# A change to a kernel

A Trainium2 kernel in raw Bass. Each change is traced through the code before it is run; then its result is given, and at the end why.

## The inputs

From the reference program:

~~~python
kernel_name = 'mk_seq_postln_d1_jaxref_r8_5f2a38'
_drawn_inputs = setup_inputs
def setup_inputs(seed: int=0):
    np.random.seed(seed)
    _w = jnp.asarray
    def _L0_attn_setup():
        import jax, jax.numpy as jnp
        import numpy as np
        import math
        B, L, D, H = (32, 64, 512, 32)
        HD = D // H
        key = jax.random.key(seed)
        ks = jax.random.split(key, 9)
        s = 1.0 / math.sqrt(D)
        return {'x': jax.random.normal(ks[0], (B, L, D), jnp.float32), 'Wq': jax.random.normal(ks[1], (D, D), jnp.float32) * s, 'bq': jax.random.normal(ks[2], (D,), jnp.float32) * s, 'Wk': jax.random.normal(ks[3], (D, D), jnp.float32) * s, 'bk': jax.random.normal(ks[4], (D,), jnp.float32) * s, 'Wv': jax.random.normal(ks[5], (D, D), jnp.float32) * s, 'bv': jax.random.normal(ks[6], (D,), jnp.float32) * s, 'Wo': jax.random.normal(ks[7], (D, D), jnp.float32) * s, 'bo': jax.random.normal(ks[8], (D,), jnp.float32) * s}
    _L0_attn_in = _L0_attn_setup()
    def _L0_ffn_setup():
        import jax, jax.numpy as jnp
        from jax import lax
        import numpy as np
        QMAX = 127.0
        key = jax.random.key(seed)
        k1, k2, k3, k4 = jax.random.split(key, 4)
        B, S, D_in, D_out = (4, 256, 512, 512)
        x = jax.random.normal(k1, (B, S, D_in), dtype=jnp.float32)
        weight_q = jax.random.randint(k2, (D_out, D_in), -127, 128, dtype=jnp.int32).astype(jnp.int8)
        weight_scale = (jax.random.uniform(k3, (D_out,), dtype=jnp.float32) + 0.5) * 0.01
        bias = jax.random.normal(k4, (D_out,), dtype=jnp.float32) * 0.02
        return {'x': x, 'weight_q': weight_q, 'weight_scale': weight_scale, 'bias': bias}
    _L0_ffn_in = _L0_ffn_setup()
    _d = {'L0_attn_x': _L0_attn_in['x'], 'L0_attn_Wq': _L0_attn_in['Wq'], 'L0_attn_bq': _L0_attn_in['bq'], 'L0_attn_Wk': _L0_attn_in['Wk'], 'L0_attn_bk': _L0_attn_in['bk'], 'L0_attn_Wv': _L0_attn_in['Wv'], 'L0_attn_bv': _L0_attn_in['bv'], 'L0_attn_Wo': _L0_attn_in['Wo'], 'L0_attn_bo': _L0_attn_in['bo'], 'L0_ffn_weight_q': _L0_ffn_in['weight_q'], 'L0_ffn_weight_scale': _L0_ffn_in['weight_scale'], 'L0_ffn_bias': _L0_ffn_in['bias']}
    _x0 = _d['L0_attn_x']
    _d['L0_attn_x'] = jax.random.normal(jax.random.fold_in(jax.random.key(seed), 1), (2, 512, 512), dtype=_x0.dtype)
    del _x0
    return _d
def setup_inputs(seed=0):
    import zlib
    import numpy as np
    out = dict(_drawn_inputs(seed))
    spreads = {}
    factors = {'L0_attn_bq': 6.112, 'L0_attn_bk': 64.0, 'L0_ffn_bias': 52.166}
    for name, (base, spread) in spreads.items():
        noise = np.random.default_rng([zlib.crc32(name.encode()), seed]).standard_normal(out[name].shape)
        drawn = base * np.exp(spread * noise) if base else spread * noise
        out[name] = jnp.asarray(drawn.astype(out[name].dtype))
    for name, factor in factors.items():
        out[name] = (out[name] * factor).astype(out[name].dtype)
    return out
~~~

## The kernel

This version passes the check below. Parts that the changes do not touch are left out, as marked.

~~~python
from contextlib import ExitStack
import concourse.bass as bass
from concourse import mybir
F32 = mybir.dt.float32
F32R = mybir.dt.float32r
BF16 = mybir.dt.bfloat16
I8 = mybir.dt.int8
I32 = mybir.dt.int32
ALU = mybir.AluOpType
ACT = mybir.ActivationFunctionType
AX = mybir.AxisListType
P = 128
B, L, D = 2, 512, 512
H, HD = 32, 16
KC = D // P
T = B * L
GH = 2
NG = H // GH
S4 = GH * B
GM = P // (GH * HD)
NB = 6
RB = NB * HD
RM = 3
UNITS = 6
V_BETWEEN = {0: 0, 2: 1, 4: 2}, {0: 3}
PV_BETWEEN = {1: 0, 2: 2, 3: 3, 5: 1}
LAST_BLOCK = 1
BIG = -3.0e38
MAGIC = 1.5 * 2.0 ** 23
KB = 1024
Q_HI, Q_MID, Q_LO = (3, 4, 5), (1, 2), (0,)
K_HI, K_MID, K_LO = (0, 2, 4), (1, 3), (5,)
def unit(u):
    return [(3, 0, 2, 512), (3, 2, 2, 512), (2, 0, 2, 384), (2, 2, 2, 384), (1, 0, 4, 256), (0, 0, 4, 128)][u]
def build(nc, xT, x, WqT, bq, WkT, bk, WvT, bv, WoT, bo, WfT, ws, fb, out):
    recips = nc.dram_tensor("recips", (KC, B, P // HD, L), F32, kind="Internal").ap()
    with ExitStack() as ctx:
        def at(name, shape, dt, offset):
            return nc.alloc_sbuf_tensor_at(name, shape, dt, offset=base + offset)
        def sem(name):
            return ctx.enter_context(nc.semaphore(name))
        base = -(-nc.sbuf_base // 32) * 32
        ctx.enter_context(nc.sbuf_tensor("arena", [P, 206 * 256], F32))
        slots_q = at("slots_q", [P, KC, NB, T], BF16, 0)
        slots_k = at("slots_k", [P, KC, NB, T], BF16, 48 * KB)
        v_all = at("v_all", [P, B * KC, D], F32, 96 * KB)
        w_hi, w_lo, x_hi, x_lo = [], [], [], []
        for w in range(2):
# ... lines 49 to 55 left out
        bias_q, bias_qs, bias_k = [at(f"bias{i}", [P, KC], F32, 192 * KB + 32 * i) for i in range(3)]
        bv_all = at("bv_all", [P, D], F32, 202 * KB)
        ring_at = (128, 136, 184, 112)
        qr = [at(f"qr{r}", [P, GH, T], BF16, ring_at[r] * KB) for r in range(4)]
        kr = [at(f"kr{r}", [P, GH, T], BF16, (ring_at[r] + 4) * KB) for r in range(4)]
        probs = [at(f"probs{r}", [P, S4 * 1280], F32, (144 + 20 * r) * KB) for r in range(2)]
        sums = at("sums", [P, KC, T // 16], F32, 200 * KB)
        pv_sb = at("pv_sb", [P, 4, L], F32, 192 * KB)
# ... lines 64 to 86 left out
        def sb(name, shape, dt):
            return ctx.enter_context(nc.sbuf_tensor(name, shape, dt))
# ... lines 89 to 95 left out
        slot = [ctx.enter_context(nc.psum_tensor(f"slot{i}", [P, 2, 512], F32)) for i in range(3)]
        pv = ctx.enter_context(nc.psum_tensor("pv", [P, 512], F32))
        mt = ctx.enter_context(nc.psum_tensor("mt", [P, 1024], BF16))
        banks = [slot[i // 2][:, i % 2, :] for i in range(6)] + [pv[:, :], mt[:, :].bitcast(F32)]
        raw_loaded = [sem(f"raw_loaded{i}") for i in range(4)]
        consts_loaded = sem("consts_loaded")
        hi_done, split_done = sem("hi_done"), sem("split_done")
        consts_done, bias_done = sem("consts_done"), sem("bias_done")
        proj_done, full_ready = sem("proj_done"), sem("full_ready")
        part_hi, part_rest, part_mid, parts_done = sem("part_hi"), sem("part_rest"), sem("part_mid"), sem("parts_done")
        copies_done, v_done = sem("copies_done"), sem("v_done")
        staged = [sem(f"staged{r}") for r in range(4)]
        rows_set = [sem(f"rows_set{r}") for r in range(4)]
        rings_ready, vring_ready, v_copied = sem("rings_ready"), sem("vring_ready"), sem("v_copied")
        s_ready, max_done, negsplit = sem("s_ready"), sem("max_done"), sem("negsplit")
        negstep = sem("negstep")
        mt_ready, mt_copied = sem("mt_ready"), sem("mt_copied")
        t_ready, exp_done, masked = sem("t_ready"), sem("exp_done"), sem("masked")
        pv_ready, pv_copied = sem("pv_ready"), sem("pv_copied")
        out_moved, sums_moved = [sem(f"out_moved{r}") for r in range(4)], sem("sums_moved")
        pool_step = sem("pool_step")
        recips_out, recips_in = sem("recips_out"), [sem(f"recips_in{m}") for m in range(KC)]
        apart = {"PE": sem("pe_apart"), "Pool": sem("pool_apart")}
        recip_done, attn_f_done, attn_hi_done, attn_done = (
            sem("recip_done"), sem("attn_f_done"), sem("attn_hi_done"), sem("attn_done"))
        wo_loaded, late_loaded, xb_loaded, scale_loaded = sem("wo_loaded"), sem("late_loaded"), sem("xb_loaded"), sem("scale_loaded")
        wo_hi_done, wo_done, wf_done, xb_done = sem("wo_hi_done"), sem("wo_done"), sem("wf_done"), sem("xb_done")
        y1_ready, z_done, mean_done, sqs_done, std_done = (
            sem("y1_ready"), sem("z_done"), sem("mean_done"), sem("sqs_done"), sem("std_done"))
        rstd_done, x1_done, amax_done, xs_done, rs_done = (
            sem("rstd_done"), sem("x1_done"), sem("amax_done"), sem("xs_done"), sem("rs_done"))
        qa_done, clip_done, xq_done, xqT_ready, xqT_done = (
            sem("qa_done"), sem("clip_done"), sem("xq_done"), sem("xqT_ready"), sem("xqT_done"))
        y2_ready, x1b_done, y_done, z2_done, mean2_done = (
            sem("y2_ready"), sem("x1b_done"), sem("y_done"), sem("z2_done"), sem("mean2_done"))
        sqs2_done, std2_done, rstd2_done, res_done = (
            sem("sqs2_done"), sem("std2_done"), sem("rstd2_done"), sem("res_done"))
        stored = [sem(f"stored{i}") for i in range(2)]
        block = ctx.enter_context(nc.Block())
        chunks = []
# ... lines 136 to 141 left out
        NC = len(chunks)
        EARLY = NC - KC
        def wait_pos(eng, s, v):
            if not isinstance(v, int) or v > 0:
                eng.wait_ge(s, v)
        def wait_apart(eng, *waits):
            for s, v in waits:
                wait_pos(eng, s, v)
            if any(not isinstance(v, int) for _, v in waits):
                eng.sem_inc(apart[eng.engine.name], 1)
        def rounds(eng, first, last, body):
            if LOOPS:
                with eng.Fori(first, last) as M:
                    for r in range(4):
                        body(4 * M + r, r, M)
            else:
                for M in range(first, last):
                    for r in range(4):
                        body(4 * M + r, r, M)
        @block.sync
        def _(sp):
            for c, (src, k, col, _, _) in enumerate(chunks):
# ... lines 164 to 166 left out
                if c == 5:
                    sp.dma_start(bias_q[:, :], bq).then_inc(consts_loaded, 16)
                    sp.dma_start(bias_k[:, :], bk).then_inc(consts_loaded, 16)
                    sp.dma_start(bv_all[:, :], bv.partition_broadcast(P)).then_inc(consts_loaded, 16)
            def stage(n, r, m):
                wait_pos(sp, t_ready, UNITS * (n - 3) if not isinstance(n, int) or n >= 4 else 0)
                for hh in range(GH):
                    p0 = (GH * r + hh) * HD
                    sp.dma_start(qr[r][0:RB, hh, :], slots_q[p0:p0 + HD, m, :, :]).then_inc(staged[r], 16)
                    sp.dma_start(kr[r][0:RB, hh, :], slots_k[p0:p0 + HD, m, :, :]).then_inc(staged[r], 16)
            def set_rows(n, r):
                sp.wait_ge(mt_copied, n + 1)
                sp.dma_start(qr[r][RB:RB + RM, :, :], negrows[:, :]).then_inc(rows_set[r], 16)
            def move_out(n, r, m):
                sp.wait_ge(pv_copied, n + 1)
                if r == 3:
                    for hh, p in ((0, 0), (1, 3 * HD)):
                        sp.dma_start(sums[64 * hh:64 * hh + 64, m, :], pv_sb[p:P:64, :, :]).then_inc(sums_moved, 16)
                for b in range(B):
                    p = 2 * GH * HD * b + HD
                    sp.dma_start(outsum[32 * r:32 * r + 32, m, 0, b * L:(b + 1) * L],
                                 pv_sb[p:p + GH * HD, r, :]).then_inc(out_moved[r], 16)
            def send(m0, m1):
                sp.wait_ge(recip_done, m1)
                for m in range(m0, m1):
                    for hh in range(GH):
                        sp.dma_start(recips[m].rearrange("b (r hh) q -> hh (b r) q", hh=GH)[hh],
                                     sums[64 * hh:64 * hh + 64, m, :]).then_inc(recips_out, 16)
            def spread(m0, m1):
                sp.wait_ge(recips_out, 32 * m1)
                for m in range(m0, m1):
                    for b in range(B):
                        sp.dma_start(outsum[:, m, 1, b * L:(b + 1) * L],
                                     recips[m, b].unsqueeze(1).broadcast_to([P // HD, HD, L])).then_inc(recips_in[m], 16)
            for s in (*out_moved, sums_moved):
                sp.sem_inc(s, 16)
            sp.wait_ge(parts_done, 13)
            sp.wait_ge(copies_done, 13)
            sp.wait_ge(proj_done, 16)
            stage(0, 0, 0)
            stage(1, 1, 0)
            sp.wait_ge(parts_done, 16)
            sp.wait_ge(copies_done, 16)
            stage(2, 2, 0)
            set_rows(0, 0)
            sp.wait_ge(v_done, 8)
            stage(3, 3, 0)
            set_rows(1, 1)
            stage(4, 0, 1)
            set_rows(2, 2)
            move_out(0, 0, 0)
            def step(k, r, M):
                stage(k + 1, (r + 1) % 4, M + (1 if r == 3 else 0))
                set_rows(k - 1, (r + 3) % 4)
                move_out(k - 3, (r + 1) % 4, M if r == 3 else M - 1)
            rounds(sp, 1, NG // 4 - 1, step)
            for r in range(4):
                k = NG - 4 + r
                if r < 3:
                    stage(k + 1, r + 1, KC - 1)
# ... lines 227 to 241 left out
            move_out(NG - 3, 1, KC - 1)
            sp.wait_ge(v_copied, NG)
            sp.dma_start(xb[:, :, :], x.rearrange("(t p) n -> p t n", p=P)).then_inc(xb_loaded, 16)
            move_out(NG - 2, 2, KC - 1)
# ... lines 246 to 256 left out
        def _(pe):
            first_chunk = {0: lambda k: 2 * k + 2, 1: lambda k: 9 + k, 2: lambda k: 13 + k, 3: lambda k: 13 + k,
                           4: lambda k: 17 + k}
            def project(blk, k, t, dst):
                mat, b = blk // 2, blk % 2
                c = slice(t * P, (t + 1) * P)
                for n, (wa, xa) in enumerate(((w_hi, x_hi), (w_lo, x_hi), (w_hi, x_lo))):
                    if mat < 2:
                        lhsT, rhs = wa[mat % 2][:, k, c], xa[b][:, k, :]
                    else:
                        lhsT, rhs = xa[b][:, k, c], wa[mat % 2][:, k, :]
                    mm = nc.tensor.matmul(dst, lhsT, rhs, start=(k == 0 and n == 0), stop=(k == KC - 1 and n == 2))
                if k == KC - 1:
                    mm.then_inc(proj_done, 1)
            for blk in range(3):
                for k in range(KC):
                    pe.wait_ge(split_done, first_chunk[blk](k))
                    for t in range(4):
                        if k == 0 and blk == 2:
                            pe.wait_ge(full_ready, t + 1)
                        project(blk, k, t, banks[4 * (blk % 2) + t])
            for blk in (3, 4):
                pe.wait_ge(split_done, first_chunk[blk](KC - 1))
                for t in range(4):
                    pe.wait_ge(full_ready, 4 * (blk - 2) + t + 1)
                    for k in range(KC):
                        project(blk, k, t, banks[4 * (blk % 2) + t])
            def project_v(t):
                if t < 2:
                    pe.wait_ge(full_ready, 15 + t)
                else:
                    pe.wait_ge(v_done, 4 + t - 1)
                for k in range(KC):
                    project(5, k, t, banks[6 + t % 2])
            def scores(k, r, u, peeled):
                i, s0, ns, width = unit(u)
                if u == 0:
                    pe.wait_ge(staged[r], 64 * ((k // 4 if isinstance(k, int) else 0) + 1) if isinstance(k, int) else 16 * (k - r) + 64)
                if peeled:
                    wait_pos(pe, max_done, UNITS * k + u - 2)
                wait_pos(pe, exp_done, UNITS * (k - 2) + u - 1 if not isinstance(k, int) or k >= 2 else 0)
                dst = slot[(2 * u) % 3]
                for n in range(ns):
                    s = s0 + n
                    hh, b = s // B, s % B
                    o = dst[:, n, :] if ns == 2 else dst[:, n * width // 512, (n * width) % 512:(n * width) % 512 + width]
                    nc.tensor.matmul(o[:, 0:width], qr[r][0:RB, hh, b * L + i * P:b * L + (i + 1) * P],
                                     kr[r][0:RB, hh, b * L:b * L + width], start=True, stop=False)
                    mm = nc.tensor.matmul(o[:, width - P:width], ident[:, :], mask[:, :], start=False, stop=True)
                mm.then_inc(s_ready, 1)
            def scores_t(n, r, u, max_before, last):
                i, s0, ns, width = unit(u)
                j = 3 - i
                if u == 0:
                    pe.wait_ge(rows_set[r], 4 * (n - r) + 16)
                pe.wait_ge(max_done, max_before)
                if last:
                    pe.wait_ge(exp_done, UNITS * n + u - 2)
                dst = slot[(2 * u + 1) % 3]
                for c in range(ns):
                    s = s0 + c
                    hh, b = s // B, s % B
                    o = dst[:, c, 0:width] if ns == 2 else dst[:, c * width // 512, (c * width) % 512:(c * width) % 512 + width]
                    mm = nc.tensor.matmul(o, kr[r][0:RB + RM, hh, b * L + j * P:b * L + (j + 1) * P],
                                          qr[r][0:RB + RM, hh, b * L + j * P:(b + 1) * L], start=True, stop=True)
                mm.then_inc(t_ready, 1)
            def values(n, r2, j):
                pe.wait_ge(masked, KC * n + j + 1)
                if j == 0:
                    pe.wait_ge(v_copied, n + 1)
                    wait_pos(pe, pv_copied, n)
                w = L - j * P
                off = sum(S4 * (L - jj * P) for jj in range(j))
                for s in range(S4):
                    hh, b = s // B, s % B
                    q = GH * b + hh
                    mm = nc.tensor.matmul(pv[32 * q:32 * q + 32, j * P:L], v_ring[r2][:, b * KC + j, 32 * hh:32 * hh + 32],
                                          probs[r2][:, off + s * w:off + (s + 1) * w], start=(j == 0), stop=(j == LAST_BLOCK))
                if j == LAST_BLOCK:
                    mm.then_inc(pv_ready, 1)
            def max_rows(n, r2):
                if isinstance(n, int) and n == 0:
                    pe.wait_ge(v_done, 8)
                wait_apart(pe, (negsplit, n + 1), (mt_copied, n))
                nc.tensor.transpose(mt[0:RM * S4 * KC, 0:P], negparts[r2][:, :, :].rearrange("p a b -> p (a b)"),
                                    ident[:, :]).then_inc(mt_ready, 1)
            def step(k, r, M, peeled=False, s=True, t=True, v=True, m=True, between={}):
                for u in range(UNITS):
                    if u in between:
                        project_v(between[u])
                    if s:
                        scores(k, r, u, peeled)
                    if v and u in PV_BETWEEN:
                        values(k - 3, (r + 1) % 2, PV_BETWEEN[u])
                    if t:
                        scores_t(k - 2, (r + 2) % 4, u, UNITS * k + u if s else UNITS * NG, not s)
                    if m and u == 2:
                        max_rows(k - 1, (r + 1) % 2)
            pe.wait_ge(consts_done, 2)
            pe.wait_ge(v_done, 4)
            pe.wait_ge(full_ready, 14)
            step(0, 0, 0, True, t=False, v=False, m=False, between=V_BETWEEN[0])
            step(1, 1, 0, True, t=False, v=False, between=V_BETWEEN[1])
            pe.wait_ge(rings_ready, 3)
            step(2, 2, 0, True, v=False)
            pe.wait_ge(rings_ready, 4)
            step(3, 3, 0)
            rounds(pe, 1, NG // 4, step)
            step(NG, 0, 0, s=False)
            step(NG + 1, 1, 0, s=False, m=False)
            for j in PV_BETWEEN.values():
                values(NG - 1, 1, j)
            rows = [slot[0][:, 0, :], slot[0][:, 1, :], pv[:, :], mt[:, :].bitcast(F32)]
            def out_proj(t, m0, m1):
                for m in range(m0, m1):
                    c = slice(t * P, (t + 1) * P)
                    for n, (a, w) in enumerate(((0, wo_hi), (1, wo_hi), (0, wo_lo))):
                        mm = nc.tensor.matmul(rows[t % 4], attn_r[:, m, a, c], w[:, m, :],
                                              start=(m == 0 and n == 0), stop=(m == KC - 1 and n == 2))
                if m1 == KC:
                    mm.then_inc(y1_ready, 1)
            def transposes(t):
                pe.wait_ge(xq_done, t + 1)
                if t >= 2:
                    pe.wait_ge(xqT_done, t - 1)
                tr = slot[1 + t % 2][:, 0, :].bitcast(BF16)
                for k in range(KC):
                    mm = nc.tensor.transpose(tr[:, k * P:(k + 1) * P], xq[t % 2][:, k * P:(k + 1) * P], ident[:, :])
                mm.then_inc(xqT_ready, 1)
            def int_layer(t):
                if t >= 2:
                    pe.wait_ge(y_done, t - 1)
                pe.wait_ge(xqT_done, t + 1)
                for k in range(KC):
                    mm = nc.tensor.matmul(slot[1 + t % 2][:, 1, :], xqT[t % 2][:, k, :], wf[:, k, :],
                                          start=(k == 0), stop=(k == KC - 1))
                mm.then_inc(y2_ready, 1)
            NT = T // P
            pe.wait_ge(exp_done, UNITS * NG)
            pe.wait_ge(mt_copied, NG)
            pe.wait_ge(wo_done, KC)
            for m in range(KC - 1):
                pe.wait_ge(attn_done, B * m + 1)
                for t in (0, 1, 3, 2):
                    if m == 0 and t == 2:
                        pe.wait_ge(pv_copied, NG)
                    out_proj(t, m, m + 1)
            pe.wait_ge(attn_done, B * (KC - 1) + 1)
# ... lines 405 to 417 left out
        def _(act):
            def hi(c):
                src, k, _, to, _ = chunks[c]
                act.wait_ge(raw_loaded[c % 4], 16 * (c // 4 + 1))
                nc.scalar.activation(to[:, k, :], raw[c % 4][:, :], ACT.Copy).then_inc(hi_done, 1)
            def evacuate(blk):
                for t in range(4):
                    n = 4 * blk + t
                    act.wait_ge(proj_done, n + 1)
                    if n >= 4:
                        act.wait_ge(parts_done, n - 3)
                    bias, scale = (bias_qs, HD ** -0.5) if blk < 2 else (bias_k, 1.0)
                    slots, h = ((slots_q, slice(3, 6)), (slots_k, slice(0, 6, 2)))[blk // 2]
                    src = banks[4 * (blk % 2) + t]
                    nc.scalar.activation(slots[:, t, h, (blk % 2) * L:(blk % 2 + 1) * L],
                                         src.unsqueeze(1).broadcast_to([P, 3, L]), ACT.Identity,
                                         bias=bias[:, t:t + 1], scale=scale).then_inc(part_hi, 1)
                    nc.scalar.activation(full[n % 4][:, :], src, ACT.Identity,
# ... lines 436 to 444 left out
            evacuate(3)
            def exps(n, r2, u):
                i, s0, ns, width = unit(u)
                act.wait_ge(t_ready, UNITS * n + u + 1)
                off = sum(S4 * w for w in (512, 384, 256, 128)[:3 - i]) + s0 * width
                o = probs[r2][:, off:off + ns * width].rearrange("p (s w) -> p s w", w=width)
                src = slot[(2 * u + 1) % 3]
                if ns == 2:
                    a = src[:, :, 0:width]
                elif width == 256:
                    a = src[:, :, :].rearrange("p a (c w) -> p (a c) w", w=width)
                else:
                    a = src[:, 0, :].rearrange("p (c w) -> p c w", w=width)
                nc.scalar.activation(o, a, ACT.Exp).then_inc(exp_done, 1)
            def step(k, r, M, t=True, v=True, m=True):
                if t:
                    wait_pos(act, pv_ready, k - 3 if not isinstance(k, int) or k >= 4 else 0)
                    for u in range(3):
                        exps(k - 2, r % 2, u)
                if m:
                    act.wait_ge(mt_ready, k)
                    rows_free(act, k, r)
                    nc.scalar.copy(negrows[:, :], mt[0:RM * S4 * KC, 0:P]).then_inc(mt_copied, 1)
                if t:
                    for u in range(3, UNITS):
                        exps(k - 2, r % 2, u)
                if v:
                    q = (r + 1) % 4
                    act.wait_ge(pv_ready, k - 2)
                    act.wait_ge(out_moved[q], 8 * (k - 3 - q) + 16)
                    act.wait_ge(sums_moved, 8 * (k - 3 - q) + 16)
                    nc.scalar.copy(pv_sb[:, q, :], pv[:, :]).then_inc(pv_copied, 1)
            def rows_free(eng, k, r):
                q = (r + 2) % 4
                if isinstance(k, int):
                    if k >= 2:
                        eng.wait_ge(rows_set[q], 16 * ((k - 2) // 4 + 1))
                else:
                    eng.wait_ge(rows_set[q], 4 * (k - r) + (16 if r >= 2 else 0))
            step(1, 1, 0, t=False, v=False)
            step(2, 2, 0, v=False)
            step(3, 3, 0)
            rounds(act, 1, NG // 4, step)
            def attn_hi(m, b):
                c = slice(b * L, (b + 1) * L)
                act.wait_ge(attn_f_done, B * m + b + 1)
                nc.scalar.activation(attn_r[:, m, 0, c], attn_f[:, m, 2, c], ACT.Copy).then_inc(attn_hi_done, 1)
            step(NG, 0, 0)
            for m in range(2):
                for b in range(B):
                    attn_hi(m, b)
            step(NG + 1, 1, 0, m=False)
            for b in range(B):
                attn_hi(2, b)
            step(NG + 2, 2, 0, t=False, m=False)
            act.wait_ge(late_loaded, 32)
            nc.scalar.copy(wf[:, :, :].rearrange("p k n -> p (k n)"),
                           wf_words[:, :, :].rearrange("p k n -> p (k n)").bitcast(I8)).then_inc(wf_done, 1)
            nc.scalar.activation(consts[:, 2:3], consts[:, 0:1], ACT.Sqrt).then_inc(wf_done, 1)
            for b in range(B):
                attn_hi(KC - 1, b)
            def first(t):
                act.wait_ge(mean_done, t + 1)
                nc.scalar.activation(sq[:, :], z[t % 2][:, :], ACT.Square, bias=stat[:, 0, t:t + 1],
                                     accum_out=stat[:, 1, t:t + 1]).then_inc(sqs_done, 1)
                act.wait_ge(sqs_done, t + 1)
                nc.scalar.activation(stat[:, 2, t:t + 1], stat[:, 1, t:t + 1], ACT.Sqrt, bias=consts[:, 0:1],
                                     scale=1.0 / D).then_inc(std_done, 1)
            def quant(t):
                act.wait_ge(rs_done, t + 1)
                if t >= 2:
                    act.wait_ge(xq_done, t - 1)
                nc.scalar.activation(qa[t % 2][:, :], x1[t % 3][:, :], ACT.Identity, bias=consts[:, 1:2],
                                     scale=stat[:, 4, t:t + 1]).then_inc(qa_done, 1)
            def copy_T(t):
                act.wait_ge(xqT_ready, t + 1)
                if t >= 2:
                    act.wait_ge(y2_ready, t - 1)
                nc.scalar.copy(xqT[t % 2][:, :, :].rearrange("p k t -> p (k t)"),
                               slot[1 + t % 2][:, 0, :].bitcast(BF16)[:, 0:D]).then_inc(xqT_done, 1)
            def second(t):
                act.wait_ge(mean2_done, t + 1)
                nc.scalar.activation(sq[:, :], z2[t % 2][:, :], ACT.Square, bias=stat[:, 5, t:t + 1],
                                     accum_out=stat[:, 6, t:t + 1]).then_inc(sqs2_done, 1)
                act.wait_ge(sqs2_done, t + 1)
                nc.scalar.activation(stat[:, 7, t:t + 1], stat[:, 6, t:t + 1], ACT.Sqrt, bias=consts[:, 0:1],
                                     scale=1.0 / D).then_inc(std2_done, 1)
            NT = T // P
# ... lines 533 to 543 left out
        def _(dve):
            nc.vector.memset(consts[:, 0:1], 1e-5).then_inc(consts_done, 1)
            nc.vector.memset(consts[:, 1:2], MAGIC).then_inc(bias_done, 1)
            def lo(c):
                _, k, _, h, to = chunks[c]
                dve.wait_ge(hi_done, c + 1)
                nc.vector.tensor_tensor(to[:, k, :], raw[c % 4][:, :], h[:, k, :].bitcast(F32),
                                        ALU.subtract).then_inc(split_done, 1)
            def parts(blk):
                slots, (h, m, l) = ((slots_q, (Q_HI, Q_MID, Q_LO)), (slots_k, (K_HI, K_MID, K_LO)))[blk // 2]
                c = slice((blk % 2) * L, (blk % 2 + 1) * L)
                for t in range(4):
                    n = 4 * blk + t
                    f = full[n % 4][:, :]
                    dve.wait_ge(full_ready, n + 1)
                    nc.vector.tensor_tensor(f, f, slots[:, t, h[0], c], ALU.subtract).then_inc(part_rest, 1)
                    dve.wait_ge(part_rest, n + 1)
                    nc.vector.tensor_copy(slots[:, t, m[0], c], f).then_inc(part_mid, 1)
                    dve.wait_ge(part_mid, n + 1)
                    nc.vector.tensor_tensor(slots[:, t, l[0], c], f, slots[:, t, m[0], c],
                                            ALU.subtract).then_inc(parts_done, 1)
                    nc.vector.tensor_copy(slots[:, t, m[1], c], slots[:, t, m[0], c]).then_inc(copies_done, 1)
            for c in range(EARLY):
                lo(c)
                if c == 7:
                    dve.wait_ge(consts_loaded, 48)
                    nc.vector.tensor_scalar(bias_qs[:, :], bias_q[:, :], HD ** -0.5, None, ALU.mult).then_inc(bias_done, 1)
            parts(0)
            parts(1)
            for c in range(EARLY, NC):
                lo(c)
            parts(2)
            parts(3)
            def values(n):
                dve.wait_ge(proj_done, 16 + n + 1)
                nc.vector.tensor_tensor(v_all[:, n, :], banks[n if n < 4 else 6 + n % 2], bv_all[:, :],
                                        ALU.add).then_inc(v_done, 1)
            for n in range(4):
                values(n)
            def maxima(k, r, u):
                i, s0, ns, width = unit(u)
                dve.wait_ge(s_ready, UNITS * k + u + 1)
                src = slot[(2 * u) % 3]
                if ns == 2:
                    a = src[:, :, 0:width]
                elif width == 256:
                    a = src[:, :, :].rearrange("p a (c w) -> p (a c) w", w=width)
                else:
                    a = src[:, 0, :].rearrange("p (c w) -> p c w", w=width)
                nc.vector.tensor_reduce(negmax[r % 2][:, s0:s0 + ns, i], a, AX.X, ALU.max, negate=True).then_inc(max_done, 1)
            def reciprocals(m0, m1):
                dve.wait_ge(sums_moved, 32 * m1 + 16)
                nc.vector.reciprocal(sums[:, m0:m1, :], sums[:, m0:m1, :]).then_inc(recip_done, m1 - m0)
            def scaled(m, b):
                c = slice(b * L, (b + 1) * L)
                for r in range(4):
                    dve.wait_ge(out_moved[r], 32 * (m + 1) + 16)
                dve.wait_ge(recips_in[m], 32)
                nc.vector.tensor_tensor(attn_f[:, m, 2, c], outsum[:, m, 0, c], outsum[:, m, 1, c],
                                        ALU.mult).then_inc(attn_f_done, 1)
            def attn_lo(m, b):
                c = slice(b * L, (b + 1) * L)
                dve.wait_ge(attn_hi_done, B * m + b + 1)
                nc.vector.tensor_tensor(attn_r[:, m, 1, c], attn_f[:, m, 2, c], attn_r[:, m, 0, c].bitcast(F32),
                                        ALU.subtract).then_inc(attn_done, 1)
            def step(k, r, M, between={}):
                wait_pos(dve, negsplit, k - 1)
                for u in range(UNITS):
                    if u in between:
                        values(4 + between[u])
                    maxima(k, r, u)
            for k in range(4):
                step(k, k, 0, V_BETWEEN[k] if k < 2 else {})
            rounds(dve, 1, NG // 4 - 1, step)
            for r in range(4):
                step(NG - 4 + r, r, KC - 1)
                if r == 0:
                    reciprocals(0, 2)
# ... lines 622 to 625 left out
            dve.wait_ge(wo_loaded, 16 * KC)
            dve.wait_ge(t_ready, UNITS * (NG - 2))
            for k in range(KC):
                nc.vector.tensor_copy(wo_hi[:, k, :], wo_raw[k][:, :]).then_inc(wo_hi_done, 1)
            for k in range(KC):
                dve.wait_ge(wo_hi_done, k + 1)
                nc.vector.tensor_tensor(wo_lo[:, k, :], wo_raw[k][:, :], wo_hi[:, k, :].bitcast(F32),
                                        ALU.subtract).then_inc(wo_done, 1)
            for m in range(2):
                for b in range(B):
                    attn_lo(m, b)
            for b in range(B):
                scaled(2, b)
            for b in range(B):
                attn_lo(2, b)
            reciprocals(KC - 1, KC)
            for b in range(B):
                scaled(KC - 1, b)
            for b in range(B):
                attn_lo(KC - 1, b)
            NT = T // P
            def residual(t):
                rows = (slot[0][:, 0, :], slot[0][:, 1, :], pv[:, :], mt[:, :].bitcast(F32))[t % 4]
                dve.wait_ge(y1_ready, t + 1)
                dve.wait_ge(xb_done, t + 1)
                if t >= 2:
                    dve.wait_ge(x1_done, t - 1)
                nc.vector.scalar_tensor_tensor(out=z[t % 2][:, :], in0=rows, scalar=0.0, in1=xb[:, t, :],
                                               op0=ALU.add, op1=ALU.add, accum_out=stat[:, 0, t:t + 1]).then_inc(z_done, 1)
            def minus_mean(t):
                dve.wait_ge(z_done, t + 1)
                nc.vector.tensor_scalar(stat[:, 0, t:t + 1], stat[:, 0, t:t + 1], -1.0 / D, None,
                                        ALU.mult).then_inc(mean_done, 1)
            def over_std(t):
                dve.wait_ge(std_done, t + 1)
                nc.vector.reciprocal(stat[:, 2, t:t + 1], stat[:, 2, t:t + 1]).then_inc(rstd_done, 1)
            def normal(t):
                dve.wait_ge(rstd_done, t + 1)
                if t >= 3:
                    dve.wait_ge(z2_done, t - 2)
                nc.vector.tensor_scalar(x1[t % 3][:, :], z[t % 2][:, :], stat[:, 0, t:t + 1], stat[:, 2, t:t + 1],
                                        ALU.add, ALU.mult).then_inc(x1_done, 1)
            def largest(t):
                dve.wait_ge(x1_done, t + 1)
                nc.vector.tensor_reduce(stat[:, 3, t:t + 1], x1[t % 3][:, :], AX.X, ALU.max,
                                        apply_absolute_value=True).then_inc(amax_done, 1)
            def step_size(t):
                dve.wait_ge(amax_done, t + 1)
                nc.vector.tensor_scalar(stat[:, 3, t:t + 1], stat[:, 3, t:t + 1], 1e-8, 1.0 / 127.0,
                                        ALU.max, ALU.mult).then_inc(xs_done, 1)
            def over_step(t):
                dve.wait_ge(xs_done, t + 1)
                nc.vector.reciprocal(stat[:, 4, t:t + 1], stat[:, 3, t:t + 1]).then_inc(rs_done, 1)
            def whole(t):
                dve.wait_ge(clip_done, t + 1)
                if t >= 2:
                    dve.wait_ge(xqT_ready, t - 1)
                nc.vector.tensor_scalar(xq[t % 2][:, :], qa[t % 2][:, :], -MAGIC, 127.0, ALU.add, ALU.min).then_inc(xq_done, 1)
            def dequant(t):
                dve.wait_ge(y2_ready, t + 1)
                if t == 0:
                    dve.wait_ge(scale_loaded, 32)
                nc.vector.scalar_tensor_tensor(out=y[t % 2][:, :], in0=slot[1 + t % 2][:, 1, :], scalar=stat[:, 3, t:t + 1],
                                               in1=ws_all[:, :], op0=ALU.mult, op1=ALU.mult).then_inc(y_done, 1)
            def residual2(t):
                dve.wait_ge(y_done, t + 1)
                dve.wait_ge(x1b_done, t + 1)
                if t >= 2:
                    dve.wait_ge(res_done, t - 1)
                nc.vector.scalar_tensor_tensor(out=z2[t % 2][:, :], in0=y[t % 2][:, :], scalar=0.0, in1=x1[t % 3][:, :],
                                               op0=ALU.add, op1=ALU.add, accum_out=stat[:, 5, t:t + 1]).then_inc(z2_done, 1)
            def minus_mean2(t):
                dve.wait_ge(z2_done, t + 1)
                nc.vector.tensor_scalar(stat[:, 5, t:t + 1], stat[:, 5, t:t + 1], -1.0 / D, None,
                                        ALU.mult).then_inc(mean2_done, 1)
            def over_std2(t):
                dve.wait_ge(std2_done, t + 1)
                nc.vector.reciprocal(stat[:, 7, t:t + 1], stat[:, 7, t:t + 1]).then_inc(rstd2_done, 1)
            residual(0)
            minus_mean(0)
# ... lines 706 to 731 left out
        def _(pool):
# ... lines 733 to 747 left out
            nc.gpsimd.memset(v_ring[1][:, :, :], 1.0).then_inc(vring_ready, 1)
            def split_max(n, r2):
                nm = negmax[r2][:, :, :].rearrange("p s i -> p (s i)")
                wait_apart(pool, (max_done, UNITS * (n + 1)), (mt_ready, n - 1))
                nc.gpsimd.tensor_copy(negparts[r2][:, 0, :], nm).then_inc(negstep, 1)
                pool.wait_ge(negstep, 3 * n + 1)
                nc.gpsimd.tensor_tensor(negrest[:, :], nm, negparts[r2][:, 0, :], ALU.subtract).then_inc(negstep, 1)
                wait_apart(pool, (negstep, 3 * n + 2))
                nc.gpsimd.tensor_copy(negparts[r2][:, 1, :], negrest[:, :]).then_inc(negstep, 1)
                pool.wait_ge(negstep, 3 * n + 3)
                nc.gpsimd.tensor_tensor(negparts[r2][:, 2, :], negrest[:, :], negparts[r2][:, 1, :],
                                        ALU.subtract).then_inc(negsplit, 1)
            def copy_v(n, r2):
                wait_apart(pool, (pv_ready, n - 1))
                nc.gpsimd.tensor_copy(v_ring[r2][:, :, HD:3 * HD],
                                      v_all[:, :, bass.ds(n * (GH * HD), GH * HD)]).then_inc(v_copied, 1)
            def zero_later(n, r2, j, u):
                wait_apart(pool, (exp_done, UNITS * n + u))
                w = L - j * P
                off = sum(S4 * (L - jj * P) for jj in range(j))
                v = probs[r2][:, off:off + S4 * w].rearrange("p (s w) -> p s w", w=w)[:, :, 0:P]
                nc.gpsimd.affine_select(out=v, in_=v, compare_op=ALU.is_ge, fill=0.0, base=0,
                                        pattern=[[0, S4], [1, P]], channel_multiplier=-1).then_inc(masked, 1)
            def step(k, r, M, t=True, m=True):
                if m:
                    split_max(k - 1, (r + 1) % 2)
                if t:
                    copy_v(k - 2, r % 2)
                    for j, u in ((0, 2), (1, 4), (2, 5), (3, 6)):
                        zero_later(k - 2, r % 2, j, u)
            step(1, 1, 0, t=False)
            pool.wait_ge(negsplit, 1)
            pool.wait_ge(vring_ready, 1)
            pool.wait_ge(v_done, 8)
            nc.gpsimd.memset(kr[3][RB:RB + RM, :, :], 1.0).then_inc(rings_ready, 1)
            pool.wait_ge(rings_ready, 4)
# ... lines 784 to 790 left out
            NT = T // P
# ... lines 792 to 796 left out
            def at_least(t):
                pool.wait_ge(qa_done, t + 1)
                nc.gpsimd.tensor_scalar(qa[t % 2][:, :], qa[t % 2][:, :], MAGIC - 128.0, None, ALU.max).then_inc(clip_done, 1)
                nc.gpsimd.tensor_tensor(x1[t % 3][:, :], x1[t % 3][:, :], fb_all[:, :], ALU.add).then_inc(x1b_done, 1)
            def result(t):
                pool.wait_ge(rstd2_done, t + 1)
                if t >= 2:
                    pool.wait_ge(stored[t % 2], 16 * (t // 2))
                nc.gpsimd.tensor_scalar(res[t % 2][:, :], z2[t % 2][:, :], stat[:, 5, t:t + 1], stat[:, 7, t:t + 1],
                                        ALU.add, ALU.mult).then_inc(res_done, 1)
# ... lines 807 to 811 left out
LOOPS = True
def kernel(**inputs):
# ... lines 814 to 830 left out
    for name, v in laid.items():
        v = np.ascontiguousarray(v)
        arrays[f"in_{name}"] = v
        args.append(nc.dram_tensor(f"in_{name}", v.shape, mybir.dt.from_np(v.dtype), kind="ExternalInput").ap())
    args.append(nc.dram_tensor("out", (T, D), F32, kind="ExternalOutput").ap())
# ... lines 836 to 839 left out
~~~

## The check

Each version is built for the chip and then run in the instruction-level simulator with its race detector on. The run must end, and the outputs must be finite and agree with the reference within bounds. A version can fail by a data race, a semaphore race, a deadlock, NaN or inf, wrong values, a read of memory that it has not written, or a refusal by the build. The simulator fills memory that was never written with NaN and refuses most reads of bytes that still belong to an earlier tile.

## Change 1, to the kernel above

~~~diff
--- before.py
+++ after.py
@@ -23,6 +23,7 @@
 RM = 3
 UNITS = 6
 V_BETWEEN = {0: 0, 2: 1, 4: 2}, {0: 3}
+V_BANK = (6, 7, 6, 6)
 PV_BETWEEN = {1: 0, 2: 2, 3: 3, 5: 1}
 LAST_BLOCK = 1
 BIG = -3.0e38
@@ -114,7 +115,7 @@
         pv_ready, pv_copied = sem("pv_ready"), sem("pv_copied")
         out_moved, sums_moved = [sem(f"out_moved{r}") for r in range(4)], sem("sums_moved")
         pool_step = sem("pool_step")
-        recips_out, recips_in = sem("recips_out"), [sem(f"recips_in{m}") for m in range(KC)]
+        recips_out, recips_in = sem("recips_out"), [[sem(f"recips_in{m}_{b}") for b in range(B)] for m in range(KC)]
         apart = {"PE": sem("pe_apart"), "Pool": sem("pool_apart")}
         recip_done, attn_f_done, attn_hi_done, attn_done = (
             sem("recip_done"), sem("attn_f_done"), sem("attn_hi_done"), sem("attn_done"))
@@ -197,7 +198,7 @@
                 for m in range(m0, m1):
                     for b in range(B):
                         sp.dma_start(outsum[:, m, 1, b * L:(b + 1) * L],
-                                     recips[m, b].unsqueeze(1).broadcast_to([P // HD, HD, L])).then_inc(recips_in[m], 16)
+                                     recips[m, b].unsqueeze(1).broadcast_to([P // HD, HD, L])).then_inc(recips_in[m][b], 16)
             for s in (*out_moved, sums_moved):
                 sp.sem_inc(s, 16)
             sp.wait_ge(parts_done, 13)
@@ -285,9 +286,9 @@
                 if t < 2:
                     pe.wait_ge(full_ready, 15 + t)
                 else:
-                    pe.wait_ge(v_done, 4 + t - 1)
+                    pe.wait_ge(v_done, 3 + t)
                 for k in range(KC):
-                    project(5, k, t, banks[6 + t % 2])
+                    project(5, k, t, banks[V_BANK[t]])
             def scores(k, r, u, peeled):
                 i, s0, ns, width = unit(u)
                 if u == 0:
@@ -320,7 +321,7 @@
                     mm = nc.tensor.matmul(o, kr[r][0:RB + RM, hh, b * L + j * P:b * L + (j + 1) * P],
                                           qr[r][0:RB + RM, hh, b * L + j * P:(b + 1) * L], start=True, stop=True)
                 mm.then_inc(t_ready, 1)
-            def values(n, r2, j):
+            def values(n, r2, j, last=LAST_BLOCK):
                 pe.wait_ge(masked, KC * n + j + 1)
                 if j == 0:
                     pe.wait_ge(v_copied, n + 1)
@@ -331,16 +332,16 @@
                     hh, b = s // B, s % B
                     q = GH * b + hh
                     mm = nc.tensor.matmul(pv[32 * q:32 * q + 32, j * P:L], v_ring[r2][:, b * KC + j, 32 * hh:32 * hh + 32],
-                                          probs[r2][:, off + s * w:off + (s + 1) * w], start=(j == 0), stop=(j == LAST_BLOCK))
-                if j == LAST_BLOCK:
+                                          probs[r2][:, off + s * w:off + (s + 1) * w], start=(j == 0), stop=(j == last))
+                if j == last:
                     mm.then_inc(pv_ready, 1)
             def max_rows(n, r2):
                 if isinstance(n, int) and n == 0:
-                    pe.wait_ge(v_done, 8)
+                    pe.wait_ge(v_done, 6)
                 wait_apart(pe, (negsplit, n + 1), (mt_copied, n))
                 nc.tensor.transpose(mt[0:RM * S4 * KC, 0:P], negparts[r2][:, :, :].rearrange("p a b -> p (a b)"),
                                     ident[:, :]).then_inc(mt_ready, 1)
-            def step(k, r, M, peeled=False, s=True, t=True, v=True, m=True, between={}):
+            def step(k, r, M, peeled=False, s=True, t=True, v=True, m=2, between={}):
                 for u in range(UNITS):
                     if u in between:
                         project_v(between[u])
@@ -350,22 +351,22 @@
                         values(k - 3, (r + 1) % 2, PV_BETWEEN[u])
                     if t:
                         scores_t(k - 2, (r + 2) % 4, u, UNITS * k + u if s else UNITS * NG, not s)
-                    if m and u == 2:
+                    if u == m:
                         max_rows(k - 1, (r + 1) % 2)
             pe.wait_ge(consts_done, 2)
             pe.wait_ge(v_done, 4)
             pe.wait_ge(full_ready, 14)
-            step(0, 0, 0, True, t=False, v=False, m=False, between=V_BETWEEN[0])
+            step(0, 0, 0, True, t=False, v=False, m=None, between=V_BETWEEN[0])
             step(1, 1, 0, True, t=False, v=False, between=V_BETWEEN[1])
             pe.wait_ge(rings_ready, 3)
             step(2, 2, 0, True, v=False)
             pe.wait_ge(rings_ready, 4)
             step(3, 3, 0)
             rounds(pe, 1, NG // 4, step)
-            step(NG, 0, 0, s=False)
-            step(NG + 1, 1, 0, s=False, m=False)
-            for j in PV_BETWEEN.values():
-                values(NG - 1, 1, j)
+            step(NG, 0, 0, s=False, m=1)
+            step(NG + 1, 1, 0, s=False, m=None)
+            for j in range(KC):
+                values(NG - 1, 1, j, last=KC - 1)
             rows = [slot[0][:, 0, :], slot[0][:, 1, :], pv[:, :], mt[:, :].bitcast(F32)]
             def out_proj(t, m0, m1):
                 for m in range(m0, m1):
@@ -456,17 +457,17 @@
                 else:
                     a = src[:, 0, :].rearrange("p (c w) -> p c w", w=width)
                 nc.scalar.activation(o, a, ACT.Exp).then_inc(exp_done, 1)
-            def step(k, r, M, t=True, v=True, m=True):
+            def step(k, r, M, t=True, v=True, m=3):
                 if t:
                     wait_pos(act, pv_ready, k - 3 if not isinstance(k, int) or k >= 4 else 0)
-                    for u in range(3):
+                    for u in range(m):
                         exps(k - 2, r % 2, u)
                 if m:
                     act.wait_ge(mt_ready, k)
                     rows_free(act, k, r)
                     nc.scalar.copy(negrows[:, :], mt[0:RM * S4 * KC, 0:P]).then_inc(mt_copied, 1)
                 if t:
-                    for u in range(3, UNITS):
+                    for u in range(m, UNITS):
                         exps(k - 2, r % 2, u)
                 if v:
                     q = (r + 1) % 4
@@ -489,14 +490,13 @@
                 c = slice(b * L, (b + 1) * L)
                 act.wait_ge(attn_f_done, B * m + b + 1)
                 nc.scalar.activation(attn_r[:, m, 0, c], attn_f[:, m, 2, c], ACT.Copy).then_inc(attn_hi_done, 1)
-            step(NG, 0, 0)
+            step(NG, 0, 0, m=2)
             for m in range(2):
                 for b in range(B):
                     attn_hi(m, b)
-            step(NG + 1, 1, 0, m=False)
+            step(NG + 1, 1, 0, v=False, m=0)
             for b in range(B):
                 attn_hi(2, b)
-            step(NG + 2, 2, 0, t=False, m=False)
             act.wait_ge(late_loaded, 32)
             nc.scalar.copy(wf[:, :, :].rearrange("p k n -> p (k n)"),
                            wf_words[:, :, :].rearrange("p k n -> p (k n)").bitcast(I8)).then_inc(wf_done, 1)
@@ -576,7 +576,7 @@
             parts(3)
             def values(n):
                 dve.wait_ge(proj_done, 16 + n + 1)
-                nc.vector.tensor_tensor(v_all[:, n, :], banks[n if n < 4 else 6 + n % 2], bv_all[:, :],
+                nc.vector.tensor_tensor(v_all[:, n, :], banks[n if n < 4 else V_BANK[n - 4]], bv_all[:, :],
                                         ALU.add).then_inc(v_done, 1)
             for n in range(4):
                 values(n)
@@ -598,7 +598,7 @@
                 c = slice(b * L, (b + 1) * L)
                 for r in range(4):
                     dve.wait_ge(out_moved[r], 32 * (m + 1) + 16)
-                dve.wait_ge(recips_in[m], 32)
+                dve.wait_ge(recips_in[m][b], 16)
                 nc.vector.tensor_tensor(attn_f[:, m, 2, c], outsum[:, m, 0, c], outsum[:, m, 1, c],
                                         ALU.mult).then_inc(attn_f_done, 1)
             def attn_lo(m, b):
@@ -636,6 +636,11 @@
                     attn_lo(m, b)
             for b in range(B):
                 scaled(2, b)
+            for n in (NG - 2, NG - 1):
+                dve.wait_ge(pv_ready, n + 1)
+                dve.wait_ge(out_moved[n % 4], 32 * (KC - 1) + 16)
+                dve.wait_ge(sums_moved, 32 * (KC - 1) + 16)
+                nc.vector.tensor_copy(pv_sb[:, n % 4, :], pv[:, :]).then_inc(pv_copied, 1)
             for b in range(B):
                 attn_lo(2, b)
             reciprocals(KC - 1, KC)
~~~

### Trace

1. Hunks in order.
   - `V_BANK = (6, 7, 6, 6)` is added. It indexes `banks`, where 6 is `pv` and 7 is `mt` viewed as F32.
   - `recips_in` becomes one semaphore per (m, b).
   - `spread` increments `recips_in[m][b]`.
   - `project_v`: the wait is respelled `3 + t`, and the destination becomes `banks[V_BANK[t]]`.
   - PE `values` gains `last`. `max_rows(0)` waits `v_done` 6 instead of 8.
   - PE `step`: `m` becomes the unit of `max_rows`. `step(NG, ...)` uses 1, and the tail runs j = 0, 1, 2, 3 with `last=KC - 1`.
   - ACT `step`: `m` becomes the split point of the exps. `step(NG)` uses 2, `step(NG + 1)` uses `v=False, m=0`, and `step(NG + 2)` is removed.
   - DVE `values` reads `banks[V_BANK[n - 4]]`.
   - `scaled` waits `recips_in[m][b]` at 16.
   - DVE gains two `pv` to `pv_sb` copies that increment `pv_copied`.

2. `recips_in`. Each semaphore receives one DMA increment of 16, and `scaled(m, b)` waits 16 on its own. The Trainium skill's DMA page says only the full 16 means all the data has landed. The slice read, `outsum[:, m, 1, c]` for that b, is exactly the slice that DMA writes. Splitting the pair loses no guard.

3. Bank trips of `project_v`. `values(4 + t)` on DVE reads the same `V_BANK[t]`, so the names agree:
   - t=0: bank 6, read by `values(4)`, which makes `v_done` 5.
   - t=1: bank 7, read by `values(5)`, which makes `v_done` 6.
   - t=2: bank 6, read by `values(6)`, which makes `v_done` 7.
   - t=3: bank 6, read by `values(7)`, which makes `v_done` 8.

   Before the change t=3 used 6 + 3 % 2 = 7.

4. Is each reuse of a bank guarded? t=2 waits `v_done` 3 + 2 = 5, which is `values(4)` done, the previous reader of bank 6. That holds. t=3 waits 3 + 3 = 6, which is `values(5)` done, the reader of bank 7. The previous reader of bank 6 is now `values(6)`, whose increment makes 7. The count is one short unless another wait supplies the order.

5. Other waits on PE ahead of `project_v(3)`. `V_BETWEEN[0]` places t=2 at step 0, u=4, and `V_BETWEEN[1]` places t=3 at step 1, u=0, ahead of its `scores`. Between them PE runs `scores(0, 0, 4, True)` and `scores(0, 0, 5, True)`. Their waits are `max_done` at 0 + 4 - 2 = 2 and 0 + 5 - 2 = 3. The `exp_done` wait is 0 for k < 2 and is skipped. The `staged` wait falls only at u=0, so step 1's comes after `project_v(3)`.
   DVE order in step 0 is: `values(4)`, maxima 0, maxima 1, `values(5)`, maxima 2, maxima 3, `values(6)`, maxima 4, maxima 5. `max_done` 3 covers maxima 2 only, and only maxima 4 (`max_done` 5) would follow `values(6)`. So nothing orders the read by `values(6)` before the write.

6. What the two accesses do. `values(6)` waits `proj_done` 16 + 6 + 1 = 23, raised by the last matmul of `project_v(2)`. It then reads all of bank 6 on 128 partitions. PE, after eight or so score matmuls, issues `project(5, 0, 3, banks[6])` with `start=True`, overwriting the same 128 x 512 floats. The Trainium skill's PSUM page names a TensorE write beside a VectorE read in one bank and quadrant as a collision, and says hardware does not arbitrate. DVE may still be held behind maxima 3 at that moment, so the write can also precede the read entirely. This is an unordered write against a read.

7. `max_rows(0)` at `v_done` 6. `mt` is bank 7, and its last V reader is now `values(5)`, which makes 6. No later projection uses bank 7, so the smaller count is right for `mt`. For `pv`, the first PE `values` waits `v_copied` 1. Pool's `copy_v(0)` runs after `pool.wait_ge(v_done, 8)`, so `values(7)` has finished with bank 6. Both later uses hold.

8. PE tail. NG = 16. `values(15, 1, j, last=3)` runs 0, 1, 2, 3. `start` occurs at j=0 over all 512 columns, and later j cover subsets, so accumulation is complete at j=3, which raises `pv_ready` to 16. Loop calls keep order 0, 2, 3, 1 with last 1. `masked` waits 61 to 64 follow Pool's order.

9. `step(NG, m=1)` on PE and `m=2` on ACT. PE issues `scores_t` u=0 and u=1, then `max_rows(15)`, which needs `negsplit` 16 and `mt_copied` 15. ACT runs exps 0 and 1 and then waits `mt_ready` 16. Pool's `split_max(15)` needs `max_done` 96 and precedes its `copy_v(14)`, so no circle forms in the printed lines. PE at u=4 needs exp 84 + 2 = 86, which is satisfied by the exps ACT issues before its copy. In ACT `step(17, m=0)`, `range(0)` is empty, the copy is skipped, and exps 0 to 5 all run.

10. Moved `pv` copies. The removed ACT waits for n = 14 and 15 were `out_moved[q]` at 8 * 12 + 16 = 112 and `sums_moved` at 112. DVE waits 32 * 3 + 16 = 112 on both, and `pv_ready` 15 then 16. `pv_copied` now has two incrementing engines. Does that mix counts? PE `values(14, j=0)` waits `pv_copied` 14, so `pv_ready` 15 follows ACT's last increment, and DVE's fifteenth comes after it. F32 PSUM to SBUF is legal for VectorE.

11. Hang check on that move. DVE reaches the copies after `scaled(2)`, which needs `recips_in[2]`. ACT reaches `attn_hi(2)` after the exps for n=15, so PE can finish `values(15)`. Where SP issues `spread` for m=2 relative to `move_out(NG - 2, ...)` is in left-out lines and is not guessed.

12. Weighing. Everything printed closes except `project_v(3)`: destination bank 6, guard `v_done` 6, required 7. It comes early, in step 1 of the attention loop, ahead of every tail change. No count or program order in the printed lines separates the PE write from the DVE read by `values(6)`, so a race detector should report it on PSUM. Wrong V rows could follow from the same cause but would be met later. The forecast is a data race on the `pv` bank.

Verdict before the run: it fails with a data race (chance of passing: 4 in 100).

### Result

The version failed with a data race.

~~~text
PsumBankConflict: PSUM bank conflict (core 0): DVE READ(pv) and the earlier PE WRITE(pv) both use PSUM bank 6, partitions 0-31, and nothing orders them: the earlier instruction is PE instruction #313 and engine DVE is only synchronized with PE instructions through #292.
Prior Instruction I-856 :  PE Matmult out=[dt.float32@pv_set:[[512, 128], [1, 512]]] in=[dt.float32r@w_lo0_53_set+512:[[2048, 128], [1, 512]], dt.float32r@x_hi1_58_set+896:[[2048, 128], [1, 128]]] start_tensor_calc=False stop_tensor_calc=False tile_size=(128, 128) tile_position=(0, 0) 
Current Instruction I-2542 : DVE TensorTensor wait:S[proj_done]>=23 out=[dt.float32@v_all_51_set+3072:[[4096, 128], [1, 512]]] in=[dt.float32@pv_set:[[512, 128], [1, 512]], dt.float32@bv_all_71_set:[[512, 128], [1, 512]]] op=AluOpType.add  update:S[v_done]++1
~~~

## Trying a fix

Step 4 found it. The prior `w_lo` matmul, with `x_hi1` offset 896 = 512 + 384, is `project_v(3)` at k=1; the DVE `proj_done` 23 read is `values(6)`. Bank 6 needs `v_done` 7, while `3 + t` gives 6. `2 * t + 1` gives 5 and 7, keeping `V_BANK`.

~~~diff
--- before.py
+++ after.py
@@ -287,5 +287,5 @@
                     pe.wait_ge(full_ready, 15 + t)
                 else:
-                    pe.wait_ge(v_done, 3 + t)
+                    pe.wait_ge(v_done, 2 * t + 1)
                 for k in range(KC):
                     project(5, k, t, banks[V_BANK[t]])
~~~

PE now writes bank 6 for t=3 only after `values(6)` has read it. The new wait closes no circle: `values(6)` needs `project_v(2)` and the maxima before it, all fed by earlier PE work. `max_rows(0)` may still wait 6, since bank 7 ends with `values(5)`. The remaining risk is the tail: the DVE copies follow `scaled(2)`, and the left-out SP order or buffer reuse could hide a second fault. A pass is likelier than not. Chance of passing: 78 in 100.

The patched version passed the check.

The run confirms that the patch cures the race in the simulator; the patched version was not run on a chip. It gives up only a start of `project_v(3)` before `values(6)` has read, which bank 6 cannot allow. Sending t=3 back to bank 7 would also mend it, but `max_rows(0)` would then need `v_done` 8. The forecast's tail doubt rested on left-out lines; the tail hunks were not tested alone.

## Why change 1 failed

The deciding rule is that two engines may not touch one PSUM bank and quadrant unordered; it is in the message and on the Trainium skill's PSUM page. Before the change, t=3 went to bank 7, so the same count of 6, `values(5)` done, was the right guard. A chip is exposed too: such a collision raises an error and mostly gives wrong reads, and an early overwrite would corrupt V.

The trace in hindsight. The forecast was right. Steps 4 and 5 decided it: 6 awaited where 7 is required, and `max_done` 3 not reaching past `values(6)`.

Step 6 miscounts: "after eight or so score matmuls". Units 4 and 5 each have ns = 4 with two matmuls per s, so 16 come between the projections; the message's #292 to #313 fits 16 plus the five projection matmuls up to k=1, n=1.

Step 11 left the place of `spread` for m=2 against `move_out(NG - 2, ...)` open on left-out lines. The patched version keeps the moved copies and the tail changes and passed, so that doubt is settled for the simulator. The trace named no second fault.

To carry over. When a write is moved to another PSUM bank, check that some wait orders it after the last earlier access to that bank by another engine in the quadrants it writes; a count that was right for the old bank can be too small for the new one.
